# A change to a kernel

A Trainium2 kernel in raw Bass. Each change is traced through the code before it is run; then its result is given, and at the end why.

## The inputs

From the reference program:

~~~python
kernel_name = 'mk_xattn_ffn_d1_seqx_r8_f5a9f1'
~~~

The reference program's inputs, by name, type and shape:

~~~text
x: float32 [16, 256, 128]
ctx_1024: float32 [16, 64, 128]
L0_xattn_Wk: float32 [128, 128]
L0_xattn_Wv: float32 [128, 128]
L0_xattn_bv: float32 [128]
L0_xattn_Wq: float32 [128, 128]
L0_xattn_bq: float32 [128]
L0_xattn_Wo: float32 [128, 128]
L0_xattn_bo: float32 [128]
L0_ffn_Wr: float32 [128, 8]
L0_ffn_br: float32 [8]
L0_ffn_W1: float32 [8, 128, 512]
L0_ffn_b1: float32 [8, 512]
L0_ffn_g1: float32 [8, 512]
L0_ffn_be1: float32 [8, 512]
L0_ffn_W2: float32 [8, 512, 128]
L0_ffn_b2: float32 [8, 128]
L0_ffn_g2: float32 [8, 128]
L0_ffn_be2: float32 [8, 128]
~~~

## The kernel

This version passes the check below. Parts that the changes do not touch are left out, as marked.

~~~python
import concourse.bass as bass
import numpy as np
from concourse import mybir
from contextlib import ExitStack
F32, F16, BF16, U32, I32 = (mybir.dt.float32, mybir.dt.float16, mybir.dt.bfloat16, mybir.dt.uint32,
                            mybir.dt.int32)
ALU = mybir.AluOpType
ACT = mybir.ActivationFunctionType
AX = mybir.AxisListType
class Count:
    def __init__(self, sem):
        self.sem, self.n = sem, 0
    def up(self, ins):
        ins.then_inc(self.sem, 1)
        self.n += 1
def build(nc, A, out):
    P = 128
    B, S, D = A["x"].shape
    KEYS = A["ctx_1024"].shape[1]
    TOKENS = B * S
    TILES = TOKENS // P
    E, _, F = A["L0_ffn_W1"].shape
    K = 2
    FC = F // P
    GT = 4
    GROUPS = TILES // GT
    EPS = 1e-5
    SCALE = float(D) ** -0.5
    CTX_TILES = B * KEYS // P
    REGION = TOKENS + P
    SLOT_TILES = K * TOKENS // P + E - 1
    SPARE = E - 1
    TRASH = (E + SPARE) * P
    PACK = 8
    PACKS = -(-SLOT_TILES // PACK)
    AHEAD = GROUPS // 2
    WHOLE = -(-(AHEAD * GT * K * P - E * (P - 1)) // P) // PACK * PACK
# ... lines 38 to 45 left out
    FIRST = 2 * GT
    assert GT * P == 2 * S and 2 * KEYS == P
    ctx = ExitStack()
    with ctx:
        def sb(name, shape, dt=F32):
            return ctx.enter_context(nc.sbuf_tensor(name, shape, dt))
        def signal(name):
            return ctx.enter_context(nc.semaphore(name))
        bank = [ctx.enter_context(nc.psum_tensor(f"bank{i}", [P, 512], F32)) for i in range(8)]
        slots = nc.dram_tensor("slot_rows", (E * REGION + SPARE * P, ROW), F16).ap()
        slot_words = slots.bitcast(U32)
        w2_sums = nc.dram_tensor("w2_sums", (2, E * D), F32).ap()
        answers = nc.dram_tensor("answers", (TRASH + K * TOKENS, D), F32).ap()
# ... lines 59 to 61 left out
        ans_v = answers[TRASH:, :].rearrange("(k g b p q) d -> k g p b (q d)", k=K, g=GROUPS, b=2, p=P)
# ... lines 63 to 66 left out
        ident = ident_wr[:, 0:P]
# ... lines 68 to 73 left out
        zero_rows = sb("zero_rows", [P, E + SPARE, ROW], F16)
        square_mask = [sb(f"square_mask{n}", [P, 2 * P + 1]) for n in range(2)]
        home_row = sb("home_row", [P, K, B, 2], U32)
# ... lines 77 to 84 left out
        x2 = sb("x2", [P, TILES, D + E])
# ... lines 86 to 103 left out
        sdT = [sb(f"sdT{n}", [c, P]) for n, c in enumerate((FIRST, TILES - FIRST))]
# ... lines 105 to 156 left out
        oh = sb("oh", [P, GROUPS, K, GT, E])
        mask = [sb(f"mask{n}", [P, GT * E], BF16) for n in range(2)]
        pick = sb("pick", [P, K, GT * E])
        pos = sb("pos", [P, 2, K, GT], U32)
        pay = [sb(f"pay{n}", [P, K, GT, ROW], F16) for n in range(2)]
# ... lines 162 to 164 left out
        gate = sb("gate", [P, K, TILES])
        shares = sb("shares", [P, K, GROUPS, GT, E])
# ... lines 167 to 173 left out
        ntri = sb("ntri", [P, E, E])
        ends_at = sb("ends_at", [P, RUNS])
        steps = sb("steps", [P, 2, RUNS])
        ended = sb("ended", [P, RUNS])
        added = sb("added", [P, 2, RUNS])
        place = sb("place", [P, 2, 2])
        row_tab = sb("row_tab", [1, SLOT_TILES], U32)
        packed = sb("packed", [1, PACKS], U32)
        tail = sb("tail", [1, E], U32)
        NX = 11
# ... lines 184 to 189 stand in the diff
        vo_all = vo[:, :, :].rearrange("p c d -> p (c d)")
        squares = vo_all[:, 0:2 * P + 1]
        s2, vv = ([sb(f"{name}_{n}", [P, 1]) for n in range(4)] for name in ("s2", "vv"))
        sd, rs = ([sb(f"{name}_{n}", [P, 2]) for n in range(4)] for name in ("sd", "rs"))
        u, ur = ([cxT[:, n * D:(n + 1) * D] for n in range(at, at + 3)] for at in (0, 3))
        rg = [sb(f"rg_{n}", [P, 1]) for n in range(4)]
        st2 = [sb(f"st2_{n}", [P, 6]) for n in range(4)]
        mv2 = [sb(f"mv2_{n}", [P, 2]) for n in range(4)]
        w_ = [cx[:, n, :] for n in range(3)]
        z = [vo_all[:, n * D:(n + 1) * D] for n in range(3, 3 + NZ)] + [cx[:, n, :] for n in range(3, 3 + NW - NZ)]
        w2_flat = w2f[:, :, :].rearrange("p c d -> p (c d)")
        HG = GROUPS // 2
        ya = [t[:, n * GT * D:(n + 1) * GT * D].rearrange("p (i d) -> p i d", i=GT)
              for t in (w1f, w2_flat) for n in range(GROUPS)]
        ya = [ya[K * g:K * g + K] for g in range(GROUPS)]
# ... lines 205 to 207 left out
        N_TAB = PACKS * PACK
        REGION_TILES = REGION // P
# ... lines 210 to 213 left out
        def repeat(row, n):
            return row.rearrange("p (a d) -> p a d", a=1).to_broadcast([1, n, row.shape[1]])
# ... lines 216 to 240 left out
        SHARE_AT = 16
        offsets_at = {SHARE_AT + 4 + 2 * g: g for g in range(2)}
        def offset_bank(g):
            if g < 2:
                return psX[g]
            return psH[(SLOT_TILES - 5 + g) % 3] if g < 5 else psY[(SLOT_TILES - 8 + g) % 3]
        def group_done(g):
            return (max(g + 1, AHEAD) * GT * K * P + E * (P - 1)) // P
# ... lines 249 to 254 left out
        def group(t, g):
            return t[:, g * GT:(g + 1) * GT, :]
        def by_place(i):
            return i % 2 * 2 + i // 2
        def per_key(t):
            return t.rearrange("p (i a) -> p i a", a=1).to_broadcast([P, GT, KEYS])
        base = bank[5][:, 64:64 + GT * E]
        rows_by = bank[5][:, 128:128 + (LEVELS - 1) * E]
        def pairs(t):
            return t.rearrange("p (b q) d -> p b q d", q=2)
        def as_row(ap, n):
            return ap.rearrange("p (a e) -> p a e", a=1).to_broadcast([ap.shape[0], n, ap.shape[1]])
        ld_wkq, ld_wv, ld_wo, ld_bq, ld_bvo, ld_br, ld_b1, ld_gb, ld_b2, ld_g2, ld_be2 = (
# ... lines 268 to 274 stand in the diff
            "ones_ready", "ident_ready", "zeros_ready", "constants"))
        PE_SETUP = ("wr_mean", "wkq", "ctxT0", "key_col", "wo", "keys0", "key_bias0", "ctxT1", "sdT0", "wvo",
                    "values0", "key_bias1", "keys1", "gains", "sdT1", "values1", "values2")
        ACT_SETUP = ("ctxT0", "key_col", "wo", "keys0", "key_bias0", "sdT0", "ctxT1", "wvo", "vb", "values0",
                     "key_bias1", "keys1", "sdT1", "values1", "values2")
        p_setup, c_setup, c_exp, c_wrc, c_wkq, s_var1, s_guess1, s_sd, s_sel = (signal(n) for n in (
            "pe_setup", "act_setup", "exp_loaded", "wr_centred", "wkq_centred", "var1_eps", "rstd1_guess", "sd1",
            "bias_rows"))
        def from_pe(eng, step):
            eng.wait_ge(p_setup, PE_SETUP.index(step) + 1)
# ... lines 285 to 290 left out
        q_wkq = signal("chain_wkq")
        p_xT, s_xT, p_score, s_smax, s_prob, s_norm, p_pT, s_pT, p_attn, s_var, s_x2, s_guess2, s_xt, s_hi, s_lo, \
            s_mask, p_rank, s_pos, p_base = (signal(n) for n in (
                "pe_xT", "xT", "pe_score", "nmax", "exp", "normed", "pe_pT", "pT", "pe_attn", "var2", "x2",
                "rstd2_guess", "xt", "pay_hi", "pay_lo", "mask", "pe_rank", "pos", "pe_base"))
        s_copy = [signal(f"pay_copy{n}") for n in range(2)]
        s_sc = [signal(f"scatter{n}") for n in range(2)]
        q_stat, q_root1, q_root2, q_max, q_sum, q_top, q_pos, q_scale, q_tab, q_gate = (signal(n) for n in (
            "chain_stat", "chain_root1", "chain_root2", "chain_max", "chain_sum", "chain_top", "chain_pos",
            "chain_scale", "chain_tables", "chain_gate"))
        s_diff, s_gexp, s_gated, s_gate = (signal(n) for n in ("gate_diff", "gate_exp", "gates_in_rows", "gates"))
        s_diag, s_share, p_share, s_shareT, p_off = (signal(n) for n in (
            "be2_diag", "shares", "pe_shares", "sharesT", "pe_offsets"))
        s_gm, s_ss, s_ss3, p_tot, s_tot, s_scale, s_w1x = (signal(n) for n in (
            "gains", "square_sums", "gain_square", "pe_totals", "totals", "scale", "w1_less_last"))
        p_rows, s_rows_, st_sums, ld_off, s_c2, p_low, s_low = (signal(n) for n in (
            "pe_w2_rows", "w2_rows", "w2_sums", "ld_offset", "c2", "pe_low", "low_copied"))
        ld_mean = [signal(f"ld_mean{h}") for h in range(2)]
        s_w2c, s_w2h, s_w2l, s_w1h, s_w1l = (signal(n) for n in (
            "w2_centred", "w2_hi", "w2_lo", "w1_hi", "w1_lo"))
        s_tail, s_zero = signal("tails"), signal("zeroed")
        s_place, p_place, s_tab = (signal(n) for n in ("places", "pe_places", "tables"))
        p_h, s_rh, s_rl, p_y, s_hsum, s_s2, s_vv, s_std1, s_u, s_ur, s_st2, s_ag2, s_std2, s_w, \
            s_rs, s_z = (signal(n) for n in (
                "pe_h", "r_hi", "r_lo", "pe_y", "sum", "square_diag", "var1", "std1",
                "affine", "relu2", "stats2", "aggr2", "std2", "gained", "rstd", "z"))
        s_row = [signal(f"rows{n}") for n in range(NX)]
        s_ans = [signal(f"answer{n}") for n in range(NZ)]
        s_rg = signal("gate_over_sd")
        s_word = [signal(f"words{n}") for n in range(NS)]
        s_backs = [signal(f"back{n}") for n in range(3)]
        s_back_last = signal("back_last_second")
        s_back = [s_backs[max(g - GROUPS + 3, 0)] for g in range(GROUPS)]
        q_res, s_res, s_out = (signal(n) for n in ("chain_result", "result", "stored"))
        def scattered(n):
# ... lines 326 to 331 stand in the diff
                  6: {10: (12,), 11: (13,), 12: (14,), 13: (15,), 21: (16, 17, 18, 19)},
                  7: {1: (20,), 2: (21,), 3: (22,), 4: (23,), 5: (24,), 6: (25,), 7: (26,), 8: (27,), 10: (28,), 11: (29,),
                      12: (30,), 13: (31,)}}
        UP_LO = {7: {14: (3,)}, 8: {4: (4,), 6: (5,), 8: (6,), 10: (7,)}}
        DOWN_SQUARES = {1: (0, 1), 2: (2, 3)}
        UP_SQUARES_MID, UP_SQUARES = {4: (1,)}, {3: (0,), 4: (2, 3)}
# ... lines 338 to 344 stand in the diff
            eng.load(regs, packed[0:1, first:last])
            return [eng.snap(r, min_val=0, max_val=P * ((1 << (BITS * PACK)) - 1)) for r in regs]
        def column(eng, reg, j):
            return eng.snap((reg >> (BITS * (j % PACK))) & ((E - 1) * P), min_val=0, max_val=(E - 1) * P)
        @block.sync
        def sync(eng):
            for h in range(2):
                tiles = slice(h * CTX_TILES // 2, (h + 1) * CTX_TILES // 2)
                eng.dma_start(cx[:, tiles, :], ctx_in[:, tiles, :]).then_inc(ld_ctx[h], 16)
            eng.dma_start(bcol[:, 0:1], A["L0_xattn_bq"].rearrange("(p o) -> p o", o=1)).then_inc(ld_bq, 16)
            def tokens(g):
                eng.dma_start(x[:, g * GT:(g + 1) * GT, :].rearrange("p (b q) d -> p b (q d)", q=2),
                              x_in[:, 2 * g:2 * g + 2, :]).then_inc(ld_x[g], 16)
# ... lines 358 to 369 left out
                eng.dma_start(w1_last[e_], A["L0_ffn_W1"][e_, D - 1:D, :].to_broadcast([P, F])
                              ).then_inc(ld_w1[e_ // H], 16)
            eng.dma_start(b2row[:, :], flat("L0_ffn_b2").rearrange("(o n) -> o n", o=1)).then_inc(ld_b2, 16)
            eng.wait_ge(s_diag, 1)
            for n in range(2):
                for i in range(GT):
                    row = (n * GT + i) * E
                    eng.dma_start(be2_diag[row:row + E, i * D:(i + 1) * D], A["L0_ffn_be2"]).then_inc(ld_be2, 16)
            def rows_of(regs, table, first, least, most):
                n = min(len(regs), table.shape[1] - first)
# ... lines 380 to 395 stand in the diff
                    eng.wait_ge(s_tab, 1)
                    for n in range(2):
                        eng.wait_ge(s_sc[n], scattered(AHEAD - 2 + n))
                    for j in range(NX):
                        tile_rows(j)
                eng.wait_ge(s_lo, g + 1)
                eng.dma_start(pay[g % 2][:, 1, :, 0:2 * D], pay[g % 2][:, 0, :, 0:2 * D]).then_inc(s_copy[g % 2], 16)
                if g in (3, 4):
                    h = g - 3
                    eng.wait_ge(s_rows_, h + 1)
# ... lines 406 to 416 left out
                eng.dma_start(slots[E * REGION:, :].rearrange("(n p) r -> p n r", p=P), zero_rows[:, E:, :]
# ... lines 418 to 420 left out
            def answers_back(g):
                done = min(group_done(g), SLOT_TILES)
                for j in range(done - NZ, done):
                    eng.wait_ge(s_ans[j % NZ], answered(j))
                for k in range(K):
                    eng.dma_start(ya[g][k].rearrange("p (b q) d -> p b (q d)", q=2), ans_v[k, g]).then_inc(
                        s_back_last if g == GROUPS - 1 and k else s_back[g], 16)
            back_at = {}
            for g in range(GROUPS - 2):
                back_at[min(max(max(back_at, default=0) + 2, group_done(g) + NX + 8), SLOT_TILES - 1)] = g
            for j in range(NX, SLOT_TILES):
                if j == NX:
                    eng.wait_ge(s_tail, 1)
                    tails = rows_of(regs[0:E] if NX // E % 2 else regs[E:], tail[:, :], 0, 0, (E - 1) * REGION + TOKENS)
                    for e_ in range(E):
                        eng.dma_start(slots[bass.ds(tails[e_], P), :], zero_rows[:, e_, :]).then_inc(s_zero, 16)
                if j == WHOLE:
                    eng.wait_ge(s_zero, 16 * (E + 1))
                    for n in range(2):
# ... lines 440 to 447 stand in the diff
                eng.wait_ge(s_res, GROUPS + b)
                eng.dma_start(out_v[:, 2 * GROUPS - 2 + b:2 * GROUPS - 1 + b, :, :],
                              pairs(ya[GROUPS - 1][1])[:, b:b + 1, :, :]).then_inc(s_out, 16)
            eng.wait_ge(s_out, 16 * (GROUPS + 1))
        @block.gpsimd
        def gpsimd(eng):
            eng.memset(ones[:, :], 1.0).then_inc(s_ones, 1)
            eng.wait_ge(s_ones, 1)
            eng.affine_select(out=ident[:, :], in_=ones[:, :], compare_op=ALU.is_equal, fill=0.0, base=0,
                              pattern=[[-1, P]], channel_multiplier=1).then_inc(s_ident, 1)
# ... lines 458 to 473 left out
            eng.iota(home_row[:, :, :, :], [[TOKENS, K], [S, B], [1, 2]], base=TRASH, channel_multiplier=2)
# ... lines 475 to 487 left out
            eng.iota(region0[:, :], [[REGION, E]], base=0, channel_multiplier=0, allow_small_or_imprecise_dtypes=True)
# ... lines 489 to 498 left out
            eng.iota(zero_rows[:, :, 2 * D:].bitcast(U32)[:, :, 0], [[P, E + SPARE]], base=0, channel_multiplier=1)
# ... lines 500 to 516 left out
            def payload_out(g, k, i):
# ... lines 518 to 520 left out
                    eng.wait_ge(s_gated, g + 1)
                if i == 0 and k == 1:
                    eng.wait_ge(s_copy[g % 2], 16 * (g // 2 + 1))
                eng.indirect_dma_start(
                    slot_words, bass.IndirectOffsetOnAxis(ap=pos[:, g % 2, k, i:i + 1], axis=0),
                    pay[g % 2][:, k, i, :].bitcast(U32), None).then_inc(s_sc[g % 2], 16)
            for g in range(GROUPS):
                for k in range(K):
                    for i in range(GT):
                        if g < GROUPS - 1 or k == 0:
                            payload_out(g, k, i)
            def answer(j):
                eng.wait_ge(s_z, j + 1)
                if j + NZ >= SLOT_TILES:
                    eng.wait_ge(s_ans[j % NZ], answered(j - NZ))
                eng.indirect_dma_start(
                    answers, bass.IndirectOffsetOnAxis(ap=words_of[:, j % NW, 0:1], axis=0),
                    z[j % NW], None).then_inc(s_ans[j % NZ], 16)
            regs = [eng.alloc_register(f"word_row{n}") for n in range(2 * E)]
            rows = []
            def words(j):
                if j == 0:
                    eng.wait_ge(s_tab, 1)
                    for n in range(2):
                        eng.wait_ge(s_sc[n], scattered(AHEAD - 2 + n))
                if j == WHOLE:
                    eng.wait_ge(s_tab, 2)
# ... lines 548 to 550 left out
                if j % E == 0:
                    half_regs = regs[j // E % 2 * E:(j // E % 2 + 1) * E]
                    table = row_tab[0:1, 0:WHOLE] if j < WHOLE else row_tab[0:1, :]
                    n = min(E, table.shape[1] - j)
                    eng.load(half_regs[0:n], table[:, j:j + n])
                    rows[:] = [eng.snap(r, min_val=0, max_val=E * REGION + (SPARE - 1) * P) for r in half_regs[0:n]]
                if j >= NW:
                    eng.wait_ge(s_ans[(j - NW) % NZ], answered(j - NW))
                eng.dma_start(words_of[:, j % NW, :], slot_words[bass.ds(rows[j % E], P), D:]).then_inc(s_word[j % NS], 16)
            for j in range(LEAD):
                words(j)
# ... lines 562 to 568 stand in the diff
        @block.tensor
        def tensor(eng):
            def mm(dst, lhsT, rhs, start=True, stop=True):
                return eng.matmul(dst, lhsT, rhs, start=start, stop=stop)
            def mm_beside(dst, lhsT, rhs, start=False):
                return eng.matmul(dst, lhsT, rhs, start=start, stop=False, skip_group_check=True)
            done = []
            def ctxT(h):
                eng.wait_ge(ld_ctx[h], 16)
                for c in range(4):
                    t = eng.transpose(bank[2 + h][:, c * P:(c + 1) * P], cx[:, h * 4 + c, :], ident[:, :])
                ends(p_setup, PE_SETUP, f"ctxT{h}", done, t)
            def keys(h):
                from_act(eng, "vb" if h else "ctxT0")
                to = bank[7 if h else 4][:, :]
                ends(p_setup, PE_SETUP, f"keys{h}", done, mm(to, wkq[:, :], cxT[:, h * 512:(h + 1) * 512]))
            def key_bias(h):
                from_act(eng, "ctxT1" if h else "key_col")
                ends(p_setup, PE_SETUP, f"key_bias{h}", done,
                     mm(bank[5][0:TILES, :], kb_col[:, :], cxT[:, h * 512:(h + 1) * 512]))
            def sd_rows(n):
                eng.wait_ge(s_sd, n + 1)
                tiles = slice(0, FIRST) if n == 0 else slice(FIRST, TILES)
                if n == 0:
                    from_act(eng, "ctxT0")
                c = tiles.stop - tiles.start
                ends(p_setup, PE_SETUP, f"sdT{n}", done,
                     eng.transpose(bank[2][0:c, 256:256 + P], dev1[:, tiles], ident[:, :]))
            def values(v):
                tiles = range(3 * v, min(3 * v + 3, CTX_TILES))
# ... lines 599 to 601 left out
                to = bank[7 if v == 1 else 6][:, 0:len(tiles) * (D + E)]
                mm(to, ones[0:1, :], repeat(vb_row[:, :], len(tiles)), stop=False)
                for c, n in enumerate(tiles):
                    t = mm(to[:, c * (D + E):(c + 1) * (D + E)], cxT[:, n * P:(n + 1) * P], wvo[:, :], False,
                           n == tiles[-1])
                ends(p_setup, PE_SETUP, f"values{v}", done, t)
            def xT_(g):
                eng.wait_ge(ld_x[g], 16)
                for i in range(GT):
                    t = eng.transpose(bank[0][:, i * P:(i + 1) * P], x[:, g * GT + i, :], ident[:, :])
                t.then_inc(p_xT, 1)
            def score_bias(g):
# ... lines 614 to 617 left out
                mm(bank[1][:, 0:GT * KEYS], sdT[n][:, :],
                   kb_tile[n][:, g * GT - first:(g + 1) * GT - first, :].rearrange("p i k -> p (i k)"), stop=False)
            def score_of(g, tiles):
                eng.wait_ge(s_xT, g + 1)
                for i in tiles:
                    b = 2 * g + i // 2
                    t = mm(bank[1][:, i * KEYS:(i + 1) * KEYS], xT[g % 2][:, i * P:(i + 1) * P],
                           kq[:, b * KEYS:(b + 1) * KEYS], False, i == GT - 1)
                if GT - 1 in tiles:
# ... lines 627 to 633 left out
            def keep(n):
                for _ in range(n):
                    mm(bank[2][:, 2 * P:], ones_b[:, 0:P], ones_b)
            def probT(g):
                eng.wait_ge(s_norm, g + 1)
                for q in range(2):
                    t = eng.transpose(bank[2][:, q * P:(q + 1) * P], prob[:, 2 * q:2 * q + 2, :].rearrange("p b k -> p (b k)"), ident[:, :])
                t.then_inc(p_pT, 1)
            def attend(g):
                eng.wait_ge(s_pT, g + 1)
                for i in range(GT):
                    b, q = i // 2, i % 2
                    rows = slice(b * KEYS, (b + 1) * KEYS)
                    t = mm_beside(attn(b, q), pT[rows, q, :], vo[rows, g, :])
# ... lines 648 to 675 left out
            def gains():
                eng.wait_ge(ld_gb, 32)
                from_act(eng, "values0")
                ends(p_setup, PE_SETUP, "gains", done,
                     eng.transpose(bank[6][:, 0:2 * NB], gb[:, :], ident[0:2 * NB, 0:2 * NB]))
            def totals():
# ... lines 682 to 684 left out
                mm(bank[6][:, 0:2 * FC + 1], ones[:, :], ss[:, :]).then_inc(p_tot, 1)
            def w_rows(h, part):
                first = h * H * FC
                if part == 0:
# ... lines 689 to 693 left out
                    mm(bank[6 + h][0:2, :], second[:, :], half(b2row, h), stop=False)
                for n in range(first + part * H * FC // 2, first + (part + 1) * H * FC // 2):
                    at_d = (n // FC) % H * D
                    t = mm(bank[6 + h][0:2, at_d:at_d + D], gm[:, n, :], w2f[:, n, :], False,
# ... lines 698 to 708 left out
            def up_low(n):
                to = low_to(n)
                eng.wait_ge(s_w1h, n + 1)
                mm(to, ident_sc[0], unit_in(w1f[:, :], n), stop=False)
                mm(to, minus16, unit(w1h, n), False).then_inc(p_low, 1)
            def down_low(n):
                to = low_to(UP_BY_PE + n)
                eng.wait_ge(s_w2h, n + 1)
                mm(to, ident_sc[1], unit_in(w2_flat, n), stop=False)
                mm(to, minus16, unit(w2h, n), False).then_inc(p_low, 1)
            def places(n):
# ... lines 720 to 724 left out
                to, c = place_bank(n), (WHOLE, N_TAB - WHOLE)[n]
                mm(to[0:1, 0:c], place[0:c, n, 0:1], ident[0:c, 0:c])
                mm(to[0:1, P:P + c // PACK], place[0:c, n, 1:2], digit_of[0:c, 0:c // PACK]).then_inc(p_place, 1)
            eng.wait_ge(s_ones, 1)
            eng.wait_ge(ld_wkq, 48)
            ends(p_setup, PE_SETUP, "wr_mean", done, mm(bank[6][:, 256:256 + E], ones[:, :], wr[:, :]))
            ends(p_setup, PE_SETUP, "wkq", done, mm(bank[0][:, 0:D], WK, WQ))
# ... lines 732 to 734 left out
            ends(p_setup, PE_SETUP, "key_col", done,
                 mm(bank[1][:, 0:TILES], WK, bcol[:, 0:1].to_broadcast([P, TILES])))
            eng.wait_ge(c_wrc, 1)
            eng.wait_ge(ld_wo, 16)
            ends(p_setup, PE_SETUP, "wo", done, mm(bank[6][:, 0:D + E], WO, ident_wr[:, :]))
# ... lines 740 to 747 left out
            mm(bank[7][:, 0:D + E], WV, woT[:, :])
            eng.wait_ge(ld_bvo, 32)
            mm(bank[7][0:1, 256:256 + D + E], bcol[:, 1:2], woT[:, :], stop=False)
            ends(p_setup, PE_SETUP, "wvo", done,
                 mm(bank[7][0:1, 256:256 + D + E], bcol[:, 2:3], ident_wr[:, :], start=False))
# ... lines 753 to 833 left out
            def up(j):
                hi, lo = (xsT[j % NX][:, n, :] for n in range(2))
                eng.wait_ge(s_row[j % NX], 16 * (j // NX + 1))
                for c in range(FC):
                    dst = psH[j % 3][:, c * P:(c + 1) * P]
                    wh, wl = (chunk(t, j, c) for t in (w1h, w1l))
                    mm(dst, wh, hi, True, False)
                    mm(dst, wh, lo, False, False)
                    t = mm(dst, wl, hi, False, True)
                t.then_inc(p_h, 1)
# ... lines 844 to 859 left out
            def chunk(t, j, c, n=P):
                return t[c][:, bass.ds(off[j], n)]
# ... lines 862 to 869 left out
            def shares_turned():
                eng.wait_ge(s_share, 1)
                for g in range(0, GROUPS, 2):
                    t = eng.transpose(psX[0][0:2 * GT * E, g // 2 * P:(g // 2 + 1) * P],
                                      shares[:, 0, g:g + 2, :, :].rearrange("p g i e -> p (g i e)"), ident[:, :])
                t.then_inc(p_share, 1)
            def offset_sums(g):
                if g == 0:
                    eng.wait_ge(ld_be2, 16 * 2 * GT)
                    eng.wait_ge(s_shareT, 1)
                elif 2 <= g < 5:
                    eng.wait_ge(s_rl, SLOT_TILES - 4 + g)
                elif g >= 5:
                    eng.wait_ge(s_u, SLOT_TILES - 7 + g)
                to = offset_bank(g)[:, :]
# ... lines 885 to 894 stand in the diff
            for j in range(2):
                addresses(j)
                up(j)
            eng.wait_ge(s_tab, 2)
            regs += pack_regs(eng, W_PACKS, PACKS)
            eng.wait_ge(s_low, UP_BY_PE + DOWN_BY_PE)
            eng.wait_ge(s_w2l, E - DOWN_BY_PE)
            eng.wait_ge(s_tail, 1)
            for p in range(SLOT_TILES):
                down_hi(p)
                if p + 2 < SLOT_TILES:
                    addresses(p + 2)
                if p + 2 < SLOT_TILES:
# ... lines 908 to 911 left out
                if p in offsets_at:
                    offset_sums(offsets_at[p])
# ... lines 914 to 916 left out
        def scalar(eng):
# ... lines 918 to 932 left out
            def values(v):
                tiles = slice(3 * v, min(3 * v + 3, CTX_TILES))
                n = tiles.stop - tiles.start
                setup(f"values{v}", vo[:, tiles, :],
# ... lines 937 to 940 left out
            def root1_guess(n):
                tiles = slice(0, FIRST) if n == 0 else slice(FIRST, TILES)
                eng.wait_ge(s_var1, n + 1)
                root_guess(ve1[:, tiles], y1[:, tiles], s_guess1)
# ... lines 945 to 950 left out
            def probs(g):
                eng.wait_ge(s_smax, g + 1)
                for i in range(GT):
                    n, to = g * GT + i, by_place(i)
                    t = eng.activation(ex[:, to, :], bank[1][:, i * KEYS:(i + 1) * KEYS], ACT.Exp, bias=nmax[:, i:i + 1],
                                       scale=rstd1[:, n:n + 1], accum_out=psum_[:, to:to + 1])
# ... lines 957 to 960 left out
            def x2_copy(g):
                eng.wait_ge(p_attn, g + 1)
                for b in range(2):
                    t = copy(x2[:, g * GT + 2 * b:g * GT + 2 * b + 2, :],
                             bank[3 + b][:, 0:2 * (D + E)].rearrange("p (q d) -> p q d", q=2))
                t.then_inc(s_x2, 1)
            def xt_(g):
                eng.wait_ge(q_root2, 7 * (g + 1))
                for i in range(GT):
                    t = eng.activation(xt[:, i, :], x2[:, g * GT + i, 0:D], ACT.Identity, bias=nmr2[:, i:i + 1],
# ... lines 971 to 998 left out
            def scaled_ident():
                eng.wait_ge(s_const, 1)
                for n in range(2):
                    eng.activation(ident_sc[n], ident[:, :], ACT.Copy, scale=sc[:, n:n + 1])
# ... lines 1003 to 1110 left out
                eng.activation(vv[j % 4][:, :], s2[j % 4][:, :], ACT.Relu).then_inc(s_vv, 1)
            def std1(j):
                eng.wait_ge(s_vv, j + 1)
                eng.activation(sd1(j), vv[j % 4][:, :], ACT.Sqrt, bias=epsS[:, 0:1], scale=1.0 / F
                               ).then_inc(s_std1, 1)
            def relu2(j):
                eng.wait_ge(s_u, j + 1)
                eng.activation(ur[j % 3], u[j % 3], ACT.Relu).then_inc(s_ur, 1)
            def std2(j):
                eng.wait_ge(s_ag2, j + 1)
# ... lines 1121 to 1127 stand in the diff
                eng.wait_ge(s_rg, j + 1)
                eng.activation(z[j % NW], w_[j % 3], ACT.Copy, scale=rg[j % 4][:, :]).then_inc(s_z, 1)
            w_down_low(0)
            w_down(4)
            w_down_low(1)
            w_down(5)
            w_down(6)
            w_down(7)
            w_down_low(2)
            w_down_low(3)
# ... lines 1138 to 1140 left out
            for p in range(SLOT_TILES + LAG2):
                if 0 < p and p + 1 < SLOT_TILES:
                    relu1(p + 1)
                if 0 <= p - 5 < SLOT_TILES - 4:
                    scaled(p - 5)
                if 0 <= p - 4 < SLOT_TILES:
                    gate_share(p - 4)
                if 0 <= p - 2 < SLOT_TILES:
                    relu2(p - 2)
                if 0 <= p - 3 < SLOT_TILES:
                    std2(p - 3)
                if 0 <= p - 1 < SLOT_TILES:
                    clipped(p - 1)
                if p < SLOT_TILES:
                    sum_(p)
                if p - 4 >= SLOT_TILES - 4:
                    scaled(p - 4)
                if 0 <= p - 1 < SLOT_TILES:
# ... lines 1159 to 1161 left out
            for g in range(GROUPS - 1):
                eng.wait_ge(s_res, g + 1)
                eng.dma_start(out_v[:, 2 * g:2 * g + 2, :, :], pairs(ya[g][1])).then_inc(s_out, 16)
        @block.vector
        def vector(eng):
            stat, root1, root2, smx, sums, tops, poss, scl, tabs, gat = (Count(q) for q in (
                q_stat, q_root1, q_root2, q_max, q_sum, q_top, q_pos, q_scale, q_tab, q_gate))
            def wkq_centred():
                wkq_ = Count(q_wkq)
                from_pe(eng, "wr_mean")
                eng.scalar_tensor_tensor(out=ident_wr[:, D:], in0=bank[6][:, 256:256 + E], scalar=-1.0 / D, in1=wr[:, :],
                                         op0=ALU.mult, op1=ALU.add).then_inc(c_wrc, 1)
# ... lines 1174 to 1180 left out
            def stats1(g):
                eng.wait_ge(ld_x[g], 16)
# ... lines 1183 to 1186 left out
            def newton(k, v, y_, yy, vyy, z, r):
# ... lines 1188 to 1192 left out
                return eng.scalar_tensor_tensor(out=z if k == 2 else r, in0=vyy, scalar=1.5, in1=a, op0=ALU.add,
                                                op1=ALU.mult)
            def var1_(n):
                tiles = slice(0, FIRST) if n == 0 else slice(FIRST, TILES)
                eng.wait_ge(q_stat, stat.n)
                eng.tensor_tensor(apart[:, tiles], st1a[:, tiles, 1], st1a[:, tiles, 4], ALU.subtract)
                stat.up(eng.scalar_tensor_tensor(out=within[:, tiles], in0=st1a[:, tiles, 2], scalar=D * EPS,
                                                 in1=st1a[:, tiles, 5], op0=ALU.add, op1=ALU.add))
                eng.wait_ge(q_stat, stat.n)
                stat.up(eng.scalar_tensor_tensor(out=apart2[:, tiles], in0=apart[:, tiles], scalar=0.25,
                                                 in1=apart[:, tiles], op0=ALU.mult, op1=ALU.mult))
                eng.wait_ge(q_stat, stat.n)
                eng.scalar_tensor_tensor(out=ve1[:, tiles], in0=within[:, tiles], scalar=1.0 / D, in1=apart2[:, tiles],
                                         op0=ALU.mult, op1=ALU.add).then_inc(s_var1, 1)
            def root1_(n):
                tiles = slice(0, FIRST) if n == 0 else slice(FIRST, TILES)
                v, y_, yy, vyy, z, r = (t[:, tiles] for t in (ve1, y1, yy1, vyy1, z1, rstd1))
# ... lines 1210 to 1216 left out
                eng.tensor_tensor(dev1[:, tiles], v, r, ALU.mult).then_inc(s_sd, 1)
                root1.up(eng.tensor_scalar(nrstd1[:, tiles], r, -1.0, None, ALU.mult))
# ... lines 1219 to 1228 left out
            def normed(g):
                eng.wait_ge(s_prob, g + 1)
                sums.up(eng.reciprocal(rsum[:, :], psum_[:, :]))
                eng.wait_ge(q_sum, sums.n)
                eng.tensor_tensor(prob[:, :, :], ex[:, :, :], per_key(rsum[:, :]), ALU.mult).then_inc(s_norm, 1)
            def stats2(g, scores=None):
# ... lines 1235 to 1237 left out
                for i in range(GT):
                    t = eng.bn_stats(st[:, i, :], x2[:, g * GT + i, 0:D])
# ... lines 1240 to 1249 left out
                eng.tensor_scalar(ve2[:, :], mv[:, :, 1], EPS, None, ALU.add).then_inc(s_var, 1)
# ... lines 1251 to 1261 left out
            def logits(g):
                eng.wait_ge(q_root2, root2.n)
                tops.up(eng.tensor_tensor(lg0[:, :, :], group(x2, g)[:, :, D:],
                                          rstd2[:, :].rearrange("p (i a) -> p i a", a=1).to_broadcast([P, GT, E]),
                                          ALU.mult))
            def logits_bias(g):
                eng.wait_ge(q_top, tops.n)
                tops.up(eng.tensor_tensor(lg[:, :, :], lg0[:, :, :],
                                          brow[:, :].rearrange("p (a e) -> p a e", a=1).to_broadcast([P, GT, E]), ALU.add))
# ... lines 1271 to 1287 left out
            def top_hot(g):
                eng.wait_ge(q_top, tops.n)
                for k in range(K):
# ... lines 1291 to 1293 left out
            def top_mask(g):
                eng.wait_ge(q_top, tops.n)
                eng.tensor_tensor(mask[g % 2][:, :].rearrange("p (i e) -> p i e", i=GT), oh[:, g, 0, :, :],
                                  oh[:, g, 1, :, :], ALU.add).then_inc(s_mask, 1)
            def picked(g):
                eng.wait_ge(p_rank, g + 1)
                poss.up(eng.tensor_tensor(pick[:, :, :], oh[:, g, :, :, :].rearrange("p k i e -> p k (i e)"),
                                          base.rearrange("p (a n) -> p a n", a=1).to_broadcast([P, K, GT * E]), ALU.mult))
            def pos_(g):
                eng.wait_ge(q_pos, poss.n)
                with nc.allow_low_precision(reason="one whole number under 2 ** 24 among zeros"):
                    eng.tensor_reduce(pos[:, g % 2, :, :], pick[:, :, :].rearrange("p k (i e) -> p k i e", i=GT), AX.X,
                                      ALU.add).then_inc(s_pos, 1)
# ... lines 1307 to 1315 left out
            def weight_scale(k):
# ... lines 1317 to 1322 left out
                if k == 0:
                    scl.up(eng.tensor_reduce(squared[:, :], bank[6][:, 0:2 * FC].rearrange("p (n c) -> p n c", c=FC), AX.X,
                                             ALU.add))
# ... lines 1326 to 1363 left out
            def whole_tiles():
                eng.tensor_reduce(digit_of[:, :], digits[:, :, :], AX.X, ALU.add)
                eng.wait_ge(p_base, AHEAD)
                tabs.up(eng.tensor_copy(cnti[:, 0:E], rows_by[:, 0:E]))
            def whole_places(k):
# ... lines 1369 to 1377 left out
                if k == 3:
                    tabs.up(eng.tensor_reduce(ends_at[:, 0:E], ntri[:, :, :], AX.X, ALU.add))
# ... lines 1380 to 1383 left out
                if k == 6:
                    eng.tensor_reduce(place[:, 0, :], added[:, :, 0:E], AX.X, ALU.add).then_inc(s_place, 1)
            def words(n):
                first, last = ((0, WHOLE), (WHOLE, SLOT_TILES))[n]
# ... lines 1388 to 1390 left out
                eng.scalar_tensor_tensor(out=row_tab[:, first:last], in0=place_bank(n)[0:1, 0:last - first],
                                         scalar=float(P), in1=slot_at[:, first:last], op0=ALU.mult, op1=ALU.add
                                         ).then_inc(s_tab, 1)
            def counts():
                eng.wait_ge(p_base, GROUPS)
                tabs.up(eng.tensor_scalar(cnti[:, :], rows_by, float(P - 1), None, ALU.add))
# ... lines 1397 to 1399 left out
            def rest_places(k):
# ... lines 1401 to 1406 left out
                if k == 2:
                    tabs.up(eng.tensor_tensor(of_two[:, :], level[:, 0:n - 1], level[:, 1:n], ALU.add))
                if k == 3:
                    eng.tensor_tensor(steps[:, 0, :], level[:, 1:1 + RUNS], level[:, E:], ALU.subtract)
                    tabs.up(eng.tensor_tensor(of_four[:, :], of_two[:, 0:n - 3], of_two[:, 2:n - 1], ALU.add))
                if k == 4:
                    eng.tensor_tensor(ends_at[:, :], of_four[:, 1:1 + RUNS], of_four[:, 5:5 + RUNS], ALU.add)
                    tabs.up(eng.tensor_tensor(steps[:, 0, :], steps[:, 0, :], region_step[:, :], ALU.add))
                if k == 5:
                    eng.tensor_scalar(steps[:, 0, RUNS - 1:], level[:, n - 1:], -1.0, float(REGION_TILES), ALU.mult, ALU.add)
# ... lines 1417 to 1419 left out
                if k == 7:
                    eng.tensor_reduce(place[:, 1, :], added[:, :, :], AX.X, ALU.add).then_inc(s_place, 1)
            def gate_diff(g):
                eng.wait_ge(q_top, tops.n)
                tiles = slice(g * GT, (g + 1) * GT)
                eng.tensor_tensor(gd[:, tiles], top[:, tiles, 1], top[:, tiles, 0], ALU.subtract).then_inc(s_diff, 1)
            def gate_rows(g, k):
                tiles = slice(g * GT, (g + 1) * GT)
                to = [pay[g % 2][:, k, :, 2 * D + 2:2 * D + 4].bitcast(F32)[:, :, 0] for k in range(K)]
                if k == 0:
                    eng.wait_ge(s_gexp, g + 1)
                    gat.up(eng.tensor_scalar(gs[:, tiles], ge_[:, tiles], 1.0, None, ALU.add))
                    return
                eng.wait_ge(q_gate, gat.n)
                if k == 1:
                    gat.up(eng.reciprocal(to[0], gs[:, tiles]))
                if k == 2:
                    eng.tensor_tensor(to[1], ge_[:, tiles], to[0], ALU.mult).then_inc(s_gated, 1)
# ... lines 1438 to 1441 left out
            def shares_():
                eng.wait_ge(s_gate, 1)
                for k in range(K):
# ... lines 1445 to 1448 left out
            def shares_added():
                first, second_ = (shares[:, k, :, :, :].rearrange("p g i e -> p g (i e)") for k in range(K))
                eng.wait_ge(q_gate, gat.n)
                eng.tensor_tensor(first, first, second_, ALU.add).then_inc(s_share, 1)
# ... lines 1453 to 1553 left out
            def square_sums(j):
                eng.wait_ge(s_hsum, j + 1)
                eng.tensor_tensor_reduce(squares[:, :], psY[j % 3][:, D:D + 2 * P + 1], square_mask[j % 2][:, :], 1.0, 0.0,
                                         ALU.mult, ALU.add, s2[j % 4][:, :]).then_inc(s_s2, 1)
            def columns(j):
                off[j] = column(eng, regs[j // PACK], j)
                for t in (c2, g2):
                    eng.lower_ap(t[:, bass.ds(off[j], D)])
            def affine(j):
                eng.wait_ge(s_rs, rooted(j + LAG1))
                eng.scalar_tensor_tensor(out=u[j % 3], in0=psY[j % 3][:, 0:D], scalar=rs1(j),
                                         in1=c2[:, bass.ds(off[j], D)], op0=ALU.mult, op1=ALU.add).then_inc(s_u, 1)
# ... lines 1566 to 1570 left out
                eng.bn_aggr(mv2[j % 4][:, :], st2[j % 4][:, :]).then_inc(s_ag2, 1)
            def gained(j):
                eng.wait_ge(s_ag2, j + 1)
                if j + LAG2 - 1 >= SLOT_TILES:
                    eng.wait_ge(s_z, j - 2)
                eng.scalar_tensor_tensor(out=w_[j % 3], in0=ur[j % 3], scalar=mv2[j % 4][:, 0:1],
                                         in1=g2[:, bass.ds(off[j], D)], op0=ALU.subtract, op1=ALU.mult).then_inc(s_w, 1)
            def roots(p):
                if p - LAG1 < SLOT_TILES:
                    eng.wait_ge(s_std1, p - LAG1 + 1)
# ... lines 1581 to 1587 stand in the diff
                    eng.wait_ge(s_tab, 2)
                    regs = pack_regs(eng, 0, PACKS)
                    shares_()
                if p == 1:
                    shares_added()
                if 0 <= p - 2 < SLOT_TILES:
                    columns(p - 2)
                if p >= LAG1:
                    roots(p)
                if 0 <= p - 3 < SLOT_TILES:
                    bstats2(p - 3)
                if 0 <= p - 2 < SLOT_TILES:
                    affine(p - 2)
                if 0 <= p - 3 < SLOT_TILES:
                    aggr2(p - 3)
                if 0 <= p - 1 < SLOT_TILES:
# ... lines 1604 to 1611 stand in the diff
                eng.wait_ge(p_off, g + 1)
                loaded(g, 0 if g == GROUPS - 1 else 1)
                with_sums = offset_bank(g)[:, :].rearrange("p (i d) -> p i d", i=GT)
                if g < 2:
                    eng.wait_ge(q_res, at[g])
                    with_sums = group(x2, g)[:, :, 0:D]
# ... lines 1618 to 1647 stand in the diff
                with_second(GROUPS - 1, slice(2 * b, 2 * b + 2))
_INS = ["x", "ctx_1024", "L0_xattn_Wk", "L0_xattn_Wv", "L0_xattn_bv", "L0_xattn_Wq", "L0_xattn_bq",
        "L0_xattn_Wo", "L0_xattn_bo", "L0_ffn_Wr", "L0_ffn_br", "L0_ffn_W1", "L0_ffn_b1", "L0_ffn_g1",
        "L0_ffn_be1", "L0_ffn_W2", "L0_ffn_b2", "L0_ffn_g2", "L0_ffn_be2"]
def kernel(**inputs):
    import concourse.bacc as bacc
    from concourse.bass_utils import run_bass_kernel_spmd
    nc = bacc.Bacc("TRN2", target_bir_lowering=False, num_devices=1)
    arrays, args = {}, {}
    for name in _INS:
# ... lines 1658 to 1665 left out
~~~

## The check

Each version is built for the chip and then run in the instruction-level simulator with its race detector on. The run must end, and the outputs must be finite and agree with the reference within bounds. A version can fail by a data race, a semaphore race, a deadlock, NaN or inf, wrong values, a read of memory that it has not written, or a refusal by the build. The simulator fills memory that was never written with NaN and refuses most reads of bytes that still belong to an earlier tile. The race detector takes semaphore waits and drains, with what follows from them, as order. Queue order serves between TensorE's matmuls and transposes, except in the row-tile case below; on another engine it does not order a compute instruction's write after an earlier compute instruction's read, whatever the distance. It also counts as data races, when nothing orders them, two engines on one PSUM bank and 32-partition quadrant, reads included; two matmuls from different row tiles of one tiling mode into one bank and quadrant; and two Pool instructions in which different Q7 cores both read or both write the same 16 partitions, the cores being counted from each operand's start partition. A wait on an engine's compute instruction covers its earlier compute instructions. Most reads of SBUF or PSUM bytes last written under another tensor's name are refused, padding included.

## Change 1, to the kernel above

~~~diff
--- before.py
+++ after.py
@@ -184,6 +184,7 @@
         NZ = 5
         xsT = [kb_room[:, n * P:(n + 1) * P].bitcast(F16).rearrange("p (h t) -> p h t", h=2) for n in range(NX)]
         NW, NS, LEAD = 2 * NZ, 8, 2
+        LATE, BEHIND = SLOT_TILES - 17, 8
         words_of = sb("words_of", [P, NW, 2], U32)
         hl = [kq[:, n * F:(n + 1) * F].bitcast(F16) for n in range(2)] + [sb("hl2", [P, 2 * F], F16)[:, :]]
         hl = [t.rearrange("p (c n t) -> p c n t", c=FC, n=2) for t in hl]
@@ -268,7 +269,7 @@
             signal("ld_" + n) for n in (
                 "wkq", "wv", "wo", "bq", "bvo", "br", "b1", "gb", "b2", "g2", "be2"))
         ld_ctx = [signal(f"ld_ctx{h}") for h in range(2)]
-        ld_x = [signal(f"ld_x{g}") for g in range(GROUPS)]
+        ld_x = [signal(f"ld_x{g}_late_words{g}") for g in range(GROUPS)]
         ld_w1 = [signal(f"ld_w1_{h}") for h in range(2)]
         ld_w2 = [signal(f"ld_w2_{h}") for h in range(2)]
         s_ones, s_ident, s_zeros, s_const = (signal(n) for n in (
@@ -326,6 +327,11 @@
             return 16 * K * GT * (n // 2 + 1)
         def answered(j):
             return 16 * (j // NZ + 1)
+        def words_landed(eng, j):
+            if j < LATE:
+                eng.wait_ge(s_word[j % NS], 16 * (j // NS + 1))
+            else:
+                eng.wait_ge(ld_x[(j - LATE) % GROUPS], 16 * ((j - LATE) // GROUPS + 2))
         LESS_LAST = {2: {2: (0,), 16: (1,), 17: (2,), 21: (3,)}, 3: {3: (4,), 5: (5,), 7: (6,), 9: (7,)}}
         CENTRE = {5: {10: (0,), 11: (1,), 12: (2,), 13: (3,), 14: (4,), 15: (5,), 17: (6,), 18: (7,), 19: (8,), 20: (9,),
                       21: (10, 11)},
@@ -338,7 +344,6 @@
         UP_HI = {5: (0, 1, 2), 6: (3, 4, 5, 6)}
         DOWN_HI = {7: (1, 2, 3)}
         UP_BY_PE, DOWN_BY_PE = 3, 4
-        FIRST_BY_PE = (2, 3, 4)
         block = ctx.enter_context(nc.Block())
         def pack_regs(eng, first, last):
             regs = [eng.alloc_register(f"pack{q}") for q in range(first, last)]
@@ -380,16 +385,23 @@
                 eng.load(regs[0:n], table[0:1, first:first + n])
                 return [eng.snap(r, min_val=least, max_val=most) for r in regs[0:n]]
             regs = [eng.alloc_register(f"row{n}") for n in range(2 * E)]
-            rows = []
+            place_of = {}
             def tile_rows(j):
                 if j >= NX:
                     eng.wait_ge(p_h, j - NX + 1)
                 if j % E == 0:
                     half_regs = regs[j // E % 2 * E:(j // E % 2 + 1) * E]
                     table = row_tab[:, 0:WHOLE] if j < WHOLE else row_tab[:, :]
-                    rows[:] = rows_of(half_regs, table, j, 0, E * REGION + (SPARE - 1) * P)
-                here = bass.ds(rows[j % E], P)
+                    rows = rows_of(half_regs, table, j, 0, E * REGION + (SPARE - 1) * P)
+                    place_of.update({j + n: row for n, row in enumerate(rows)})
+                here = bass.ds(place_of[j], P)
                 eng.dma_start_transpose(xsT[j % NX], slots[here, 0:2 * D]).then_inc(s_row[j % NX], 16)
+            def late_words(j):
+                eng.wait_ge(s_ans[(j - NW) % NZ], answered(j - NW))
+                if j >= LATE + GROUPS:
+                    eng.wait_ge(s_rg, j - GROUPS + 1)
+                eng.dma_start(words_of[:, j % NW, :], slot_words[bass.ds(place_of[j], P), D:]
+                              ).then_inc(ld_x[(j - LATE) % GROUPS], 16)
             for g in range(GROUPS):
                 if g == GROUPS - 1:
                     eng.wait_ge(p_score, GROUPS)
@@ -440,8 +452,12 @@
                         eng.wait_ge(s_sc[n], scattered(GROUPS - 2 + n))
                     eng.wait_ge(s_tab, 2)
                 tile_rows(j)
+                if j - BEHIND >= LATE:
+                    late_words(j - BEHIND)
                 if j in back_at:
                     answers_back(back_at[j])
+            for j in range(SLOT_TILES - BEHIND, SLOT_TILES):
+                late_words(j)
             for g in range(GROUPS - 2, GROUPS):
                 answers_back(g)
             for b in range(2):
@@ -562,7 +578,7 @@
             for p in range(SLOT_TILES + 4):
                 if 0 <= p - 4 < SLOT_TILES:
                     answer(p - 4)
-                if p + LEAD < SLOT_TILES:
+                if p + LEAD < LATE:
                     words(p + LEAD)
                 if p % 3 == 2 and p // 3 < GT:
                     payload_out(GROUPS - 1, 1, p // 3)
@@ -885,10 +901,7 @@
                 of = slice(g % 2 * GT * E, (g % 2 + 1) * GT * E)
                 t = mm(to, partsT[of, g // 2 * P:(g // 2 + 1) * P], be2_diag[of, :], True, g < 2)
                 if g >= 2:
-                    t = mm(to, ident[:, :], group(x2, g)[:, :, 0:D], False, g not in FIRST_BY_PE)
-                if g in FIRST_BY_PE:
-                    eng.wait_ge(s_back[g], 16 * K * (GROUPS - 2))
-                    t = mm(to, ident[:, :], ya[g][0], False, True)
+                    t = mm(to, ident[:, :], group(x2, g)[:, :, 0:D], False, True)
                 t.then_inc(p_off, 1)
             eng.wait_ge(s_low, UP_BY_PE)
             eng.wait_ge(s_w1l, E - UP_BY_PE)
@@ -1121,7 +1134,7 @@
                 eng.activation(sd2(j), mv2[j % 4][:, 1:2], ACT.Sqrt, bias=epsS[:, 1:2]).then_inc(s_std2, 1)
             def gate_share(j):
                 eng.wait_ge(s_rs, rooted(j + LAG2))
-                eng.wait_ge(s_word[j % NS], 16 * (j // NS + 1))
+                words_landed(eng, j)
                 eng.activation(rg[j % 4][:, :], rs2(j), ACT.Copy, scale=words_of[:, j % NW, 1:2].bitcast(F32)
                                ).then_inc(s_rg, 1)
             def scaled(j):
@@ -1581,7 +1594,16 @@
                 else:
                     eng.wait_ge(s_std2, p - LAG2 + 1)
                 eng.reciprocal(rs[p % 4][:, :], sd[p % 4][:, :]).then_inc(s_rs, 1)
+            res = Count(q_res)
+            at = {}
+            def with_x(g):
+                eng.wait_ge(p_off, g + 1)
+                xg = group(x2, g)[:, :, 0:D]
+                res.up(eng.tensor_tensor(xg, offset_bank(g)[:, :].rearrange("p (i d) -> p i d", i=GT), xg, ALU.add))
+                at[g] = res.n
             for p in range(SLOT_TILES + LAG2):
+                if p - 3 in offsets_at:
+                    with_x(offsets_at[p - 3])
                 if p < SLOT_TILES:
                     r_lo(p)
                 if p == 0:
@@ -1604,8 +1626,6 @@
                     square_sums(p - 1)
                 if 0 <= p - 3 < SLOT_TILES:
                     gained(p - 3)
-            res = Count(q_res)
-            at = {}
             def loaded(g, k):
                 eng.wait_ge(s_back[g], 16 * (K * (GROUPS - 2) if g < GROUPS - 2 else k + 1))
             def with_first(g):
@@ -1618,30 +1638,15 @@
                 res.up(eng.tensor_tensor(ya[g][0], with_sums, ya[g][0], ALU.add))
                 at[g] = res.n
             def with_second(g, tiles):
-                if g in FIRST_BY_PE:
-                    eng.wait_ge(p_off, g + 1)
-                    loaded(g, 1)
-                    sums = offset_bank(g)[:, :].rearrange("p (i d) -> p i d", i=GT)
-                else:
-                    eng.wait_ge(q_res, at[g])
-                    if g == GROUPS - 1:
-                        eng.wait_ge(s_back_last, 16)
-                    sums = ya[g][0]
-                eng.tensor_tensor(ya[g][1][:, tiles, :], sums[:, tiles, :], ya[g][1][:, tiles, :], ALU.add
+                eng.wait_ge(q_res, at[g])
+                if g == GROUPS - 1:
+                    eng.wait_ge(s_back_last, 16)
+                eng.tensor_tensor(ya[g][1][:, tiles, :], ya[g][0][:, tiles, :], ya[g][1][:, tiles, :], ALU.add
                                   ).then_inc(s_res, 1)
-            def with_x(g):
-                eng.wait_ge(p_off, g + 1)
-                xg = group(x2, g)[:, :, 0:D]
-                res.up(eng.tensor_tensor(xg, offset_bank(g)[:, :].rearrange("p (i d) -> p i d", i=GT), xg, ALU.add))
-                at[g] = res.n
-            with_x(0)
-            with_x(1)
             with_first(0)
             for g in range(GROUPS - 2):
-                if g < GROUPS - 3 and g + 1 not in FIRST_BY_PE:
-                    with_first(g + 1)
+                with_first(g + 1)
                 with_second(g, slice(0, GT))
-            with_first(GROUPS - 2)
             with_second(GROUPS - 2, slice(0, GT))
             with_first(GROUPS - 1)
             for b in range(2):
~~~

### Trace

1. The hunks in order.
- Constants `LATE`, `BEHIND`.
- `ld_x` gets new names, which mark a second use.
- New helper `words_landed`, on `s_word` or `ld_x`.
- `FIRST_BY_PE` removed.
- Sync: `place_of` replaces `rows`; new `late_words` writes `words_of` and increments `ld_x`.
- Sync loop: calls `late_words(j - BEHIND)`, then a closing loop of eight.
- Pool: `words` stops at `LATE`.
- Tensor: `offset_sums` loses its `ya` matmul and the `s_back` wait.
- Scalar: `gate_share` uses `words_landed`.
- Vector: `with_x` moves into the main loop; `with_second` always reads `ya[g][0]`; `with_first` runs for every group.

2. Numbers. `GT * P == 2 * S` gives S = 256, and KEYS = 64. The context has 8 tiles, so B = 16, TOKENS = 4096, TILES = 32, GROUPS = 8. With E = 8, SLOT_TILES = 71, PACKS = 9 and WHOLE = 24. So LATE = 54, NZ = 5, NW = 10, NS = 8, LEAD = 2, NX = 11.

3. Counts on `ld_x`. `tokens(g)` brings each to 16. Late words 54..61 bring them to 32, 62..69 to 48, and 70 brings `ld_x[0]` to 64. `words_landed` waits for 32, 48 and 64, which agrees. Can a second increment mix with the first? Word 62 waits `s_rg` >= 55, which gate_share(54) raises after its own wait for 32. Word 54 waits for answer(44), long after the token waits for 16 in `xT_` and `stats1`, because tile 44 descends from them. Closed.

4. Registers in `place_of`. Words 54 are issued after `tile_rows(62)`. Tile 54 belongs to block 6 (48..55); its half of `regs` is next loaded at block 8, tile 64. Words 55 are issued after tile 63, before that load. Words 56 follow tile 64, and block 7 sits in the other half. Words 63..70 come after the loop with nothing reloaded. The load for the tails happens at tile 11, long before. Closed.

5. Reuse of `words_of`. Slot `j % 10` was last read by gate_share(j-10) and by answer(j-10) as its offsets. `late_words(j)` waits `answered(j - NW)`, and answer(j-10) follows gate_share(j-10) through `s_z`. If that wait really means answer(j-10), the reuse is ordered. Whether it does is tested in step 7. The source rows were scattered before the waits at `j == WHOLE` on the same sync queue.

6. Deadlock. At sync trip 62, tile_rows(62) needs p_h of tile 51, and late_words(54) needs answer(44). Neither needs tile 63. At trip 70, tile_rows(70) and late_words(62) precede `answers_back(5)`, whose `group_done` is 55, so it waits for answers 50..54, whose words are already issued. The closing loop waits for answers 53..60 and gates up to 62, all reachable with rows issued through 70. No cycle is seen.

7. Waits that left Pool with `words`. The removed calls carried `eng.wait_ge(s_ans[(j - NW) % NZ], answered(j - NW))`. In the passing code answer(j) is issued at p = j + 4, and the trip before, p = j + 3, ran words(j + 5), which waited for answer(j - 5). Thus two answers on the same semaphore never overlapped. For j >= 66 there is no words(j + 5), and `if j + NZ >= SLOT_TILES:` supplies the same wait explicitly.

Now the last words on Pool is words(53), at p = 51, waiting for answer(43). Answer(48), at p = 52, is still covered. Answer(49), at p = 53, has no Pool wait for answer(44), and the condition 49 + 5 >= 71 is false. The same holds for answers 49 through 65.

8. Can another path supply the order? answer(49) waits `s_z` >= 50. scaled(49) waits `s_rg` >= 50, and gate_share(49) waits for words(49), which waited only for answer(39). For late tiles, gate_share(54) needs late_words(54), which waits for answer(44), while the needed predecessor of answer(54) is answer(49). So the path always reaches back ten tiles, never five. Sync's `answers_back` calls trail by about 19 tiles and do not cover it.

9. What the missing order does. `s_ans[4]` counts answers 4, 9, ..., 44, 49. `late_words(54)` waits for answered(44) = 16 * 9 = 144. Answers through 39 give 128. Answers 44 and 49 may both be in flight, each adding sixteen single increments, so 144 can be met by part of each. The Trainium skill's DMA page states exactly this hazard for two DMAs in flight on one semaphore, and says that DMAs through the same engine are not ordered in completion. Pool issue order therefore does not help. The wait at 144 can be met by different increments: a semaphore race, repeated for the following late words. This also corrects step 5: the release of the `words_of` slot, and of `z[j % NW]` through gate_share, is no longer assured.

10. Remaining places: vector and tensor. `offsets_at` is {20: 0, 22: 1}, so `with_x` runs at vector trips 23 and 25, after `p_off` 1 and 2. It reads `psX` in PSUM and x2 in SBUF, one PSUM input, legal. It updates groups 0 and 1 only, while the matmuls on x2 use groups 2 and up. `at[0]` and `at[1]` are set before `with_first`. The producers of the shares run on earlier trips as far as printed; some tensor and scalar lines there are left out.

11. Tail. `with_first(g + 1)` for g = 0..5 covers groups 1..6, and group 7 follows. Each `with_second` waits `at[g]`, set by its own group. `with_first` still calls `loaded`, at 16 * 2 * 6 = 192 for groups below 6, which replaces the removed `s_back` wait on TensorE. The matmul group for g >= 2 now ends at the x2 matmul with stop True. Group 7's second half is covered by `s_back_last`. Closed.

12. Weighing. Register lifetime, `ld_x` counts and the tail hold. The one fault is the lost five-tile order between answers 49..65, first exposed at answer(49) against answer(44) and the sync wait for 144. The explicit guard in `answer` still starts at tile 66. Any later stale-slot data race follows from that same ambiguous wait, so the semaphore race should be reported first.

Verdict before the run: it fails with a semaphore race (chance of passing: 8 in 100).

### Result

The version failed with a semaphore race.

~~~text
SemaphoreRace: Pool (I-2023) increments semaphore 238:answer4 from 144 to 160 and is not ordered after SP (I-11994)'s wait for it >= 144, which can be met by Pool (I-1971) (incremented it to 144) and also by this update: on hardware the wait may pass after either.
~~~

## Trying a fix

Steps 7 to 9 found this. The update from 144 to 160 on `answer4` is answer(49); I-1971 is answer(44), and SP waits in late_words(54). Pool must wait for answer(j - NZ) from j = 49 on, since its last words(53) covers only answer(48). The printed guard can supply that.

~~~diff
--- before.py
+++ after.py
@@ -548,5 +548,5 @@
             def answer(j):
                 eng.wait_ge(s_z, j + 1)
-                if j + NZ >= SLOT_TILES:
+                if j + NZ >= LATE:
                     eng.wait_ge(s_ans[j % NZ], answered(j - NZ))
                 eng.indirect_dma_start(
~~~

Answer(49) then waits for 144 on its own semaphore, so its increments are ordered after those that SP's wait counts; answers 50 to 70 follow alike. Each wait names an answer issued five tiles earlier on the same queue, so it should not add a cycle. The slots of `words_of` and `z` are again released by the right answer. What remains is a fault hidden behind this one, such as the early `with_x` against left-out lines. Chance of passing: 85 in 100.

The patched version passed the check.

The patched version passed the simulator's check; it was not run on a chip. The patch cures the fault and keeps Sync's late words. It gives up only the overlap of answers five tiles apart, which the kernel before the change did not have either. The try's flat "SP waits in late_words(54)" is only likely: `answers_back(4)`, at trip 66, also waits for `answered(44)`. The check found no other fault.

## Why change 1 failed

The deciding rule stands in the message and in the Trainium skill's DMA page: two DMAs in flight that share a semaphore can fill each other's count. Before the change, the wait inside Pool's `words(j + 5)`, and from tile 66 the explicit one in `answer`, kept one answer at a time on each `s_ans` semaphore. A chip is exposed too: through gate_share(54) the wait guards `z[4]`, which answer(44) may still be reading. The damage itself is not run.

The trace in hindsight. Steps 7 to 9 decided it. Step 5's conditional closing was corrected in step 9.

Step 6 holds at "`group_done` is 55, so it waits for answers 50..54": (6 * 4 * 2 * 128 + 8 * 127) // 128 is 55, and `back_at` takes min(55 + 11 + 8, 70) = 70 for g = 5. Step 8 is inexact at "trail by about 19 tiles": the calls at trips 58, 60, 62, 64, 66 and 70 have `group_done` 39, 39, 39, 39, 47 and 55, so they trail by 15 to 25. Its conclusion holds: they do not order Pool's answers.

The patched version's pass settles step 6's deadlock doubt and steps 10 and 11 for the simulator. Step 10 leaned partly on left-out lines.

To carry over. When DMA-issuing work moves to another queue, list the waits the removed calls gave the old queue, and check, for each wait on a completion semaphore shared by DMAs there, that every increment it does not count is still ordered after that wait or after the increments that it counts.
